# Reordering of the attention-phase loop on ScalarE and VectorE: GELU and gating tiles, transposes of the second norm, value splitting and token sums

A Trainium2 kernel in raw Bass, reviewed for correctness before it was run.

## The reference

~~~python
import numpy as np
import jax
import jax.numpy as jnp
def _softmax(x, axis=-1):
    return jax.nn.softmax(x, axis=axis)
def _gelu(x):
    return jax.nn.gelu(x, approximate=True)
def _silu(x):
    return jax.nn.silu(x)
def _sigmoid(x):
    return jax.nn.sigmoid(x)
def _layernorm(x, axis=-1, eps=1e-05):
    m = jnp.mean(x, axis=axis, keepdims=True)
    v = jnp.var(x, axis=axis, keepdims=True)
    return (x - m) / jnp.sqrt(v + eps)
def _scatter_add(tgt, idx, src, axis=0):
    return tgt.at[idx].add(src)
def _segment_sum(src, seg, n):
    return jax.ops.segment_sum(src, seg, n)
kernel_name = 'mk_seq_preln_d1_jaxref_r4_a655c6'
def setup_inputs(seed: int=0):
    np.random.seed(seed)
    _w = jnp.asarray
    def _L0_attn_setup():
        import jax, jax.numpy as jnp
        import numpy as np
        DIM = 512
        HEAD_DIM = 128
        NH = DIM // HEAD_DIM
        CHUNK = 128
        def _forward(x, Wq, bq, Wk, bk, Wv, bv, Wbeta, bbeta, Walpha, balpha):
            B, T, D = x.shape
            H, S, C = (NH, HEAD_DIM, CHUNK)
            q = (x @ Wq + bq).reshape(B, T, H, S)
            k = (x @ Wk + bk).reshape(B, T, H, S)
            v = (x @ Wv + bv).reshape(B, T, H, S)
            k = k / jnp.maximum(jnp.linalg.norm(k, axis=-1, keepdims=True), 1e-12)
            alpha_val = jax.nn.sigmoid(x @ Walpha + balpha).reshape(B, T, H, 1)
            beta = jax.nn.softplus(x @ Wbeta + bbeta).reshape(B, T, H, 1)
            pad = -T % C
            def padt(t):
                return jnp.pad(t, ((0, 0), (0, pad), (0, 0), (0, 0))) if pad else t
            qp, kp, vp = (padt(q), padt(k), padt(v))
            ap, bp = (padt(alpha_val), padt(beta))
            Tp = T + pad
            n = Tp // C
            def ch(t):
                return t.reshape(B, n, C, H, t.shape[-1]).transpose(0, 1, 3, 2, 4)
            qc, kc, vc, bc = (ch(qp), ch(kp), ch(vp), ch(bp))
            cla = jnp.cumsum(jnp.log(ch(ap) + 1e-06), axis=3)
            decay = jnp.exp(cla - jnp.swapaxes(cla, -1, -2))
            causal = jnp.tril(jnp.ones((C, C), dtype=bool))
            decay = jnp.where(causal, decay, 0.0)
            attn = jnp.einsum('bnhcd,bnhed->bnhce', qc, kc) * jnp.swapaxes(bc, -1, -2) * decay
            y_local = jnp.einsum('bnhce,bnhed->bnhcd', attn, vc)
            chunk_decay = jnp.exp(cla)
            cla_end = cla[:, :, :, -1:, :]
            total_decay = jnp.exp(cla_end)
            decay_to_end = jnp.exp(cla_end - cla)
            kw = kc * bc * decay_to_end
            delta = jnp.einsum('bnhcd,bnhce->bnhde', vc, kw)
            state0 = jnp.zeros((B, H, S, S), x.dtype)
            def step(state, inp):
                q_i, yloc_i, cd_i, td_i, d_i = inp
                y_glob = jnp.einsum('bhce,bhde->bhcd', q_i, state) * cd_i
                new_state = state * td_i + d_i
                return (new_state, y_glob + yloc_i)
            xs = (jnp.moveaxis(qc, 1, 0), jnp.moveaxis(y_local, 1, 0), jnp.moveaxis(chunk_decay, 1, 0), jnp.moveaxis(total_decay, 1, 0), jnp.moveaxis(delta, 1, 0))
            final_state, y_chunks = jax.lax.scan(step, state0, xs)
            y = jnp.moveaxis(y_chunks, 0, 1)
            y = y.transpose(0, 1, 3, 2, 4).reshape(B, Tp, D)[:, :T, :]
            surprise = jnp.linalg.norm(y_local, axis=-1).mean(axis=-1)
            surprise = surprise.reshape(B, -1, 1).mean(axis=1, keepdims=True)
            return (y, final_state, surprise, alpha_val)
        def _reference_tuple_inner(x, Wq, bq, Wk, bk, Wv, bv, Wbeta, bbeta, Walpha, balpha):
            return _forward(x, Wq, bq, Wk, bk, Wv, bv, Wbeta, bbeta, Walpha, balpha)
        key = jax.random.key(seed)
        ks = jax.random.split(key, 6)
        B, T = (2, 1024)
        s = 1.0 / np.sqrt(DIM)
        def lin(k, out_dim):
            k1, k2 = jax.random.split(k)
            W = jax.random.uniform(k1, (DIM, out_dim), minval=-s, maxval=s, dtype=jnp.float32)
            b = jax.random.uniform(k2, (out_dim,), minval=-s, maxval=s, dtype=jnp.float32)
            return (W, b)
        Wq, bq = lin(ks[0], NH * HEAD_DIM)
        Wk, bk = lin(ks[1], NH * HEAD_DIM)
        Wv, bv = lin(ks[2], NH * HEAD_DIM)
        Wbeta, bbeta = lin(ks[3], NH)
        Walpha, _ = lin(ks[4], NH)
        balpha = jnp.full((NH,), 2.0, dtype=jnp.float32)
        x = jax.random.normal(ks[5], (B, T, DIM), dtype=jnp.float32)
        return {'x': x, 'Wq': Wq, 'bq': bq, 'Wk': Wk, 'bk': bk, 'Wv': Wv, 'bv': bv, 'Wbeta': Wbeta, 'bbeta': bbeta, 'Walpha': Walpha, 'balpha': balpha}
    _L0_attn_in = _L0_attn_setup()
    def _L0_ffn_setup():
        import jax, jax.numpy as jnp
        import numpy as np
        BLOCK_SIZE = 32
        HIDDEN_SIZE = 512
        MLP_DIM = 4096
        NVFP4_LUT = jnp.array([0.0, 0.5, 1.0, 1.5, 2.0, 3.0, 4.0, 6.0, 0.0, -0.5, -1.0, -1.5, -2.0, -3.0, -4.0, -6.0], dtype=jnp.float32)
        def dequant_nvfp4(W_packed, scales, block=BLOCK_SIZE):
            N = W_packed.shape[0]
            low = W_packed & 15
            high = W_packed >> 4 & 15
            idx = jnp.stack([low, high], axis=-1).reshape(N, -1)
            vals = NVFP4_LUT[idx]
            K = vals.shape[1]
            vals = vals.reshape(N, K // block, block) * scales[:, :, None]
            return vals.reshape(N, K)
        key = jax.random.key(seed)
        ks = jax.random.split(key, 7)
        x = jax.random.normal(ks[0], (4, 32, HIDDEN_SIZE), dtype=jnp.float32)
        gate_W_packed = jax.random.randint(ks[1], (MLP_DIM, HIDDEN_SIZE // 2), 0, 64, dtype=jnp.int32)
        gate_scales = jax.random.uniform(ks[2], (MLP_DIM, HIDDEN_SIZE // BLOCK_SIZE), dtype=jnp.float32) * 0.1 + 0.001
        up_W_packed = jax.random.randint(ks[3], (MLP_DIM, HIDDEN_SIZE // 2), 0, 64, dtype=jnp.int32)
        up_scales = jax.random.uniform(ks[4], (MLP_DIM, HIDDEN_SIZE // BLOCK_SIZE), dtype=jnp.float32) * 0.1 + 0.001
        down_W_packed = jax.random.randint(ks[5], (HIDDEN_SIZE, MLP_DIM // 2), 0, 64, dtype=jnp.int32)
        down_scales = jax.random.uniform(ks[6], (HIDDEN_SIZE, MLP_DIM // BLOCK_SIZE), dtype=jnp.float32) * 0.1 + 0.001
        return {'x': x, 'gate_W_packed': gate_W_packed, 'gate_scales': gate_scales, 'up_W_packed': up_W_packed, 'up_scales': up_scales, 'down_W_packed': down_W_packed, 'down_scales': down_scales}
    _L0_ffn_in = _L0_ffn_setup()
    _d = {'L0_attn_x': _L0_attn_in['x'], 'L0_attn_Wq': _L0_attn_in['Wq'], 'L0_attn_bq': _L0_attn_in['bq'], 'L0_attn_Wk': _L0_attn_in['Wk'], 'L0_attn_bk': _L0_attn_in['bk'], 'L0_attn_Wv': _L0_attn_in['Wv'], 'L0_attn_bv': _L0_attn_in['bv'], 'L0_attn_Wbeta': _L0_attn_in['Wbeta'], 'L0_attn_bbeta': _L0_attn_in['bbeta'], 'L0_attn_Walpha': _L0_attn_in['Walpha'], 'L0_attn_balpha': _L0_attn_in['balpha'], 'L0_ffn_gate_W_packed': _L0_ffn_in['gate_W_packed'], 'L0_ffn_gate_scales': _L0_ffn_in['gate_scales'], 'L0_ffn_up_W_packed': _L0_ffn_in['up_W_packed'], 'L0_ffn_up_scales': _L0_ffn_in['up_scales'], 'L0_ffn_down_W_packed': _L0_ffn_in['down_W_packed'], 'L0_ffn_down_scales': _L0_ffn_in['down_scales']}
    _x0 = _d['L0_attn_x']
    _d['L0_attn_x'] = jax.random.normal(jax.random.fold_in(jax.random.key(seed), 1), (4, 512, 512), dtype=_x0.dtype)
    del _x0
    return _d
def reference(L0_attn_x, L0_attn_Wq, L0_attn_bq, L0_attn_Wk, L0_attn_bk, L0_attn_Wv, L0_attn_bv, L0_attn_Wbeta, L0_attn_bbeta, L0_attn_Walpha, L0_attn_balpha, L0_ffn_gate_W_packed, L0_ffn_gate_scales, L0_ffn_up_W_packed, L0_ffn_up_scales, L0_ffn_down_W_packed, L0_ffn_down_scales):
    def _L0_attn_ref(x, Wq, bq, Wk, bk, Wv, bv, Wbeta, bbeta, Walpha, balpha):
        import jax, jax.numpy as jnp
        import numpy as np
        DIM = 512
        HEAD_DIM = 128
        NH = DIM // HEAD_DIM
        CHUNK = 128
        def _forward(x, Wq, bq, Wk, bk, Wv, bv, Wbeta, bbeta, Walpha, balpha):
            B, T, D = x.shape
            H, S, C = (NH, HEAD_DIM, CHUNK)
            q = (x @ Wq + bq).reshape(B, T, H, S)
            k = (x @ Wk + bk).reshape(B, T, H, S)
            v = (x @ Wv + bv).reshape(B, T, H, S)
            k = k / jnp.maximum(jnp.linalg.norm(k, axis=-1, keepdims=True), 1e-12)
            alpha_val = jax.nn.sigmoid(x @ Walpha + balpha).reshape(B, T, H, 1)
            beta = jax.nn.softplus(x @ Wbeta + bbeta).reshape(B, T, H, 1)
            pad = -T % C
            def padt(t):
                return jnp.pad(t, ((0, 0), (0, pad), (0, 0), (0, 0))) if pad else t
            qp, kp, vp = (padt(q), padt(k), padt(v))
            ap, bp = (padt(alpha_val), padt(beta))
            Tp = T + pad
            n = Tp // C
            def ch(t):
                return t.reshape(B, n, C, H, t.shape[-1]).transpose(0, 1, 3, 2, 4)
            qc, kc, vc, bc = (ch(qp), ch(kp), ch(vp), ch(bp))
            cla = jnp.cumsum(jnp.log(ch(ap) + 1e-06), axis=3)
            decay = jnp.exp(cla - jnp.swapaxes(cla, -1, -2))
            causal = jnp.tril(jnp.ones((C, C), dtype=bool))
            decay = jnp.where(causal, decay, 0.0)
            attn = jnp.einsum('bnhcd,bnhed->bnhce', qc, kc) * jnp.swapaxes(bc, -1, -2) * decay
            y_local = jnp.einsum('bnhce,bnhed->bnhcd', attn, vc)
            chunk_decay = jnp.exp(cla)
            cla_end = cla[:, :, :, -1:, :]
            total_decay = jnp.exp(cla_end)
            decay_to_end = jnp.exp(cla_end - cla)
            kw = kc * bc * decay_to_end
            delta = jnp.einsum('bnhcd,bnhce->bnhde', vc, kw)
            state0 = jnp.zeros((B, H, S, S), x.dtype)
            def step(state, inp):
                q_i, yloc_i, cd_i, td_i, d_i = inp
                y_glob = jnp.einsum('bhce,bhde->bhcd', q_i, state) * cd_i
                new_state = state * td_i + d_i
                return (new_state, y_glob + yloc_i)
            xs = (jnp.moveaxis(qc, 1, 0), jnp.moveaxis(y_local, 1, 0), jnp.moveaxis(chunk_decay, 1, 0), jnp.moveaxis(total_decay, 1, 0), jnp.moveaxis(delta, 1, 0))
            final_state, y_chunks = jax.lax.scan(step, state0, xs)
            y = jnp.moveaxis(y_chunks, 0, 1)
            y = y.transpose(0, 1, 3, 2, 4).reshape(B, Tp, D)[:, :T, :]
            surprise = jnp.linalg.norm(y_local, axis=-1).mean(axis=-1)
            surprise = surprise.reshape(B, -1, 1).mean(axis=1, keepdims=True)
            return (y, final_state, surprise, alpha_val)
        def _reference_tuple_inner(x, Wq, bq, Wk, bk, Wv, bv, Wbeta, bbeta, Walpha, balpha):
            return _forward(x, Wq, bq, Wk, bk, Wv, bv, Wbeta, bbeta, Walpha, balpha)
        return _reference_tuple_inner(x, Wq, bq, Wk, bk, Wv, bv, Wbeta, bbeta, Walpha, balpha)[0]
    def _L0_ffn_ref(x, gate_W_packed, gate_scales, up_W_packed, up_scales, down_W_packed, down_scales):
        import jax, jax.numpy as jnp
        import numpy as np
        BLOCK_SIZE = 32
        HIDDEN_SIZE = 512
        MLP_DIM = 4096
        NVFP4_LUT = jnp.array([0.0, 0.5, 1.0, 1.5, 2.0, 3.0, 4.0, 6.0, 0.0, -0.5, -1.0, -1.5, -2.0, -3.0, -4.0, -6.0], dtype=jnp.float32)
        def dequant_nvfp4(W_packed, scales, block=BLOCK_SIZE):
            N = W_packed.shape[0]
            low = W_packed & 15
            high = W_packed >> 4 & 15
            idx = jnp.stack([low, high], axis=-1).reshape(N, -1)
            vals = NVFP4_LUT[idx]
            K = vals.shape[1]
            vals = vals.reshape(N, K // block, block) * scales[:, :, None]
            return vals.reshape(N, K)
        B, S, H = x.shape
        xt = x.reshape(B * S, H)
        Wg = dequant_nvfp4(gate_W_packed, gate_scales)
        Wu = dequant_nvfp4(up_W_packed, up_scales)
        Wd = dequant_nvfp4(down_W_packed, down_scales)
        gate = jnp.einsum('th,nh->tn', xt, Wg)
        up = jnp.einsum('th,nh->tn', xt, Wu)
        gelu = jnp.tanh(0.7978845608028654 * (gate + 0.044715 * gate ** 3)) * gate * 0.5 + gate * 0.5
        inter = gelu * up
        out = jnp.einsum('tn,hn->th', inter, Wd)
        return out.reshape(B, S, H)
    x = L0_attn_x
    x = x + _L0_attn_ref(_layernorm(x, axis=-1), L0_attn_Wq, L0_attn_bq, L0_attn_Wk, L0_attn_bk, L0_attn_Wv, L0_attn_bv, L0_attn_Wbeta, L0_attn_bbeta, L0_attn_Walpha, L0_attn_balpha)
    x = x + _L0_ffn_ref(_layernorm(x, axis=-1), L0_ffn_gate_W_packed, L0_ffn_gate_scales, L0_ffn_up_W_packed, L0_ffn_up_scales, L0_ffn_down_W_packed, L0_ffn_down_scales)
    return x
_drawn_inputs = setup_inputs
def setup_inputs(seed=0):
    import zlib
    import numpy as np
    out = dict(_drawn_inputs(seed))
    spreads = {'L0_attn_balpha': (2.0, 0.2)}
    factors = {'L0_attn_bbeta': 6.467}
    for name, (base, spread) in spreads.items():
        noise = np.random.default_rng([zlib.crc32(name.encode()), seed]).standard_normal(out[name].shape)
        drawn = base * np.exp(spread * noise) if base else spread * noise
        out[name] = jnp.asarray(drawn.astype(out[name].dtype))
    for name, factor in factors.items():
        out[name] = (out[name] * factor).astype(out[name].dtype)
    return out
~~~

## The kernel before

This version passed the check below.

Parts that the change does not touch are left out, as marked.

~~~python
from contextlib import ExitStack
import concourse.bass as bass
from concourse import mybir
F32 = mybir.dt.float32
F16 = mybir.dt.float16
I32 = mybir.dt.int32
ALU = mybir.AluOpType
ACT = mybir.ActivationFunctionType
NT = 16
NG = 8
NI = NG * 16
XS = 2.0 ** 9
QS = 2.0 ** 10
WS = 2.0 ** 8
IS = 2.0 ** -2
LS = 2.0 ** 8
CODE = WS * 2.0 ** 14
VS = 2.0 ** 4
KS = 2.0 ** 6
AS = 2.0 ** 2
RS = 2.0 ** 4
SS = 2.0 ** -6
SPLIT = 8
# ... lines 24 to 30 left out
class Banks:
    def __init__(self, ring):
        self.ring, self.turn, self.freed = ring, 0, {bank: [] for bank in range(8)}
    def take(self, pe, *free):
        bank = self.ring[self.turn % len(self.ring)]
        self.turn += 1
        for sem, value in self.freed[bank]:
            pe.wait_ge(sem, value)
        self.freed[bank] = free
        return bank
KQ = [(kind, h) for h in range(4) for kind in "kq"]
QKV_EARLY = dict(zip((4, 5, 6, 7, 9, 11, 13, 15), [(kind, 0, h) for kind in "kq" for h in range(4)]))
QKV_FIRST = [("k", 1, 2), ("q", 1, 2), ("k", 1, 3), ("q", 1, 3)]
XP = [(0, 0), (1, 0), (0, 1)]
WORDER = {2: 0, 1: 4, 0: 8}
LA, BETA, CD, TD, W2B = 0, 5, 6, 7, 8
GS = 1.0 / (XS * WS)
def fills(T):
# ... lines 49 to 52 left out
    if T == 0:
        out.insert(0, ("k", 1, 1))
    elif T + 3 < NT:
        out.append(("v", (T + 3) // 4, (T + 3) % 4))
    return out
SEVEN = tuple(range(8, 31))
SEVEN_PAIRS = tuple(m for n in SEVEN for m in (2 * n, 2 * n + 1))
IN_TURN = ("P1", "P2", "P5", "P6", "P3", "P7", "P4")
DEQUANTED = (0, 1, 4, 5, 8, 9)
APART = 6
# ... lines 63 to 68 left out
ILO = {}
for _i in sorted((i for i in range(NI) if i // 4 not in SEVEN), key=nth):
    ILO[_i] = 1 + sum(on_pool(j) == on_pool(_i) for j in ILO)
PRODUCT = {name: n + 1 for n, name in enumerate(("P1", "P5", "P2", "P6", "P7", "P4", "P3"))}
COMBINED = {name: n + 1 for n, name in enumerate(("C11", "C22", "C12"))}
PIECES = {name: n + 1 for n, name in enumerate(("C22", "C21", "even"))}
# ... lines 75 to 84 left out
def pair_base(kind, m, each):
    return each * (2 * (m - 8) + (kind == "up"))
LAST = 46
def plain(k):
# ... lines 89 to 91 left out
WHI, WLO = {}, {}
for _k in range(48):
    _hi, _lo = (max([0, *(pair[1] for pair in d.values())]) for d in (WHI, WLO))
    if plain(_k):
        WHI[_k], WLO[_k] = (_hi + 1, _hi + 2), (_lo + 1, _lo + 2)
    elif second(_k):
        WHI[_k] = (_hi + 1, _hi + 2)
    else:
# ... lines 100 to 104 left out
FINISHED = {finished_in(k): k for k in range(10, 48)}
# ... lines 106 to 114 left out
def block_kernel(nc, x, wqkv, bqk, bv, wab, bab, codes, scales, out, cla, kept):
    with ExitStack() as ctx:
        def sb(name, shape, dt):
            return ctx.enter_context(nc.sbuf_tensor(name, shape, dt))
        def sem(name):
            return ctx.enter_context(nc.semaphore(name))
        X1 = sb("X1", [128, NT, 512], F32)
        XT = sb("XT", [128, 2, 4, NT * 128], F16)
        WR0 = sb("WR0", [128, 2, 12, 512], F16)
        WR1 = sb("WR1", [128, 2, 12, 512], F16)
        REG = sb("REG", [128, 2, 2, 2048], F32)
# ... lines 126 to 160 left out
        WRX = bigA[:, :].bitcast(F16).rearrange("p (g a s k n) -> p g a s k n", g=2, a=2, s=3, k=2)
        GX = [two(bigD[:, 0:512].bitcast(F16)), two(bigD[:, 512:1024].bitcast(F16))]
        GX = [[two(half_set[:, a, :]) for a in range(2)] for half_set in GX]
# ... lines 164 to 170 left out
        WDX = [[sides(E3[:, 0:512]), sides(E3[:, 512:1024]), XT[:, :, 0:2, 1792:2048]],
               [sides(E2[:, 1024:1536]), sides(E2[:, 1536:2048]), sides(tb[:, :])]]
        raw, scl = [load[:, j, :] for j in (0, 2)], [load[:, j, :].bitcast(F32) for j in (1, 3)]
        vals = {"gate": two(load[:, 2:4, :].rearrange("p a n -> p (a n)").bitcast(F32)), "up": two(bigB[:, 1024:2048])}
        def wide(kind, g, a, j):
            if kind == "up":
                return WRX[:, g % 2, a, j]
            if kind == "down":
# ... lines 179 to 182 left out
        TB = [REG[:, b % 2, b // 2, :].bitcast(F16).rearrange("p (a t k n) -> p a t k n", a=2, t=4, k=2)
              for b in range(4)]
        WR = [WR0, WR1]
        def sums_in(buf, at):
            return [buf[:, q // 2, at + 2 * (q % 2):at + 2 * (q % 2) + 2, :].bitcast(F32) for q in range(4)]
        R = [sums_in(WR1, 8), [two(REG[:, 1, 1, 512 * q:512 * q + 512]) for q in range(4)],
# ... lines 189 to 200 left out
        PS = [ctx.enter_context(nc.psum_tensor(f"ps{i}", [128, 512], F32)) for i in range(8)]
# ... lines 202 to 233 left out
        def X1_of(n, half, odd):
            rows_ = X1[:, row(n, 2 * half):row(n, 2 * half) + 2, :]
            return rows_.rearrange("p t (u e n) -> p t u e n", u=2, e=2)[:, :, :, odd, :]
        def pair(i):
            return (PS[4], PS[5]) if i > 10 and i % 2 else (PS[2], PS[3])
        def half_bank(kind, name):
# ... lines 240 to 259 left out
        s_setup = sem("s_setup")
        s_stat = {tag: sem(f"s_stat_{tag}") for tag in ("n1", "n2")}
        s_rstd = {tag: sem(f"s_rstd_{tag}") for tag in ("n1", "n2")}
        s_xh = {tag: sem(f"s_xh_{tag}") for tag in ("n1", "n2")}
        s_turn = {tag: sem(f"s_turn_{tag}") for tag in ("n1", "n2")}
        s_hi = {tag: sem(f"s_hi_{tag}") for tag in ("n1", "n2")}
        s_lo = {tag: sem(f"s_lo_{tag}") for tag in ("n1", "n2")}
        s_logit, s_wabh, s_wab, s_wqh, s_wql = (sem(n) for n in ("s_logit", "s_wabh", "s_wab", "s_wqh", "s_wql"))
        s_mm = {kind: sem(f"s_mm_{kind}") for kind in "qkv"}
# ... lines 269 to 280 left out
        s_state, s_yla, s_x1 = (sem(n) for n in ("s_state", "s_yla", "s_x1"))
        s_gu = {kind: sem(f"s_mm_{kind}") for kind in ("gate", "up")}
        s_gelu, s_inter = sem("s_gelu"), sem("s_inter")
        s_ihi, s_ilov, s_ilop, s_dn, s_ev = (sem(n) for n in ("s_ihi", "s_ilov", "s_ilop", "s_dn", "s_ev"))
# ... lines 285 to 310 left out
        def _(eng):
            pe = Waits(eng)
            def turn(tag, T):
                s = T % 2
                pe.wait_ge(s_xh[tag], T + 1)
# ... lines 316 to 318 left out
                for kt in range(4):
                    if tag == "n2":
                        src = xh[:, s, 256 * (kt // 2) + kt % 2:256 * (kt // 2) + 256:2]
                    else:
# ... lines 323 to 483 left out
            def upgate(i):
                g, b, j = i // 16, (i % 16) // 4, i % 4
                buf = WR[g % 2]
                pg, pu = pair(i)
                if i == 11:
                    pe.wait_ge(s_attn, NT)
                    for sm5, value in banks.freed[5]:
                        pe.wait_ge(sm5, value)
                elif i >= 12:
                    pe.wait_ge(s_inter, i - 1)
                elif i >= 1:
                    pe.wait_ge(s_inter, i)
                pe.wait_ge(s_hi["n2"], 4 * b + 4)
                pe.wait_ge(s_lo["n2"], 4 * b + 4)
                for o, bank, kind in ((0, pg, "gate"), (4, pu, "up")):
                    for c in range(2):
                        for nib in range(2):
                            weights(6 * g + o // 2 + c, nib)
                    n = 0
                    for kt in range(4):
                        for xp, wp in XP:
                            mm = eng.matmul(bank[:, :], buf[:, wp, o + kt, 128 * j:128 * j + 128],
                                            XT[:, xp, kt, 512 * b:512 * b + 512], start=(n == 0), stop=(n == 11))
                            n += 1
                    mm.then_inc(s_gu[kind], 1)
            def products(kind, m, n, tt):
                g, b, u = m // 8, m % 8 // 2, m % 2
# ... lines 511 to 513 left out
                if m == 8:
                    pe.wait_ge(s_inter, 15 if kind == "gate" else 16)
                    if kind == "up":
                        for sm0, value in (*banks.freed[0], *banks.freed[1]):
                            pe.wait_ge(sm0, value)
                elif kind == "gate":
                    pe.wait_ge(s_gelu, piece(m - 1, "C21"))
                else:
# ... lines 522 to 545 left out
                product("P5", left(0, o0), sums(0))
                if kind == "up":
                    pe.wait_ge(s_comb, pair_base("gate", m, 3) + COMBINED["C11"])
                elif m > 8:
                    pe.wait_ge(s_comb, pair_base("up", m - 1, 3) + COMBINED["C11"])
                else:
                    pe.wait_ge(s_inter, 16)
# ... lines 553 to 606 left out
            def seven_first(kind, m, n):
                if m % 2 == 0 and kind == "gate":
                    seven(n, "P1", us=(0,))
                    seven(n, "P2", us=(0,))
                elif m % 2 == 0:
                    seven(n, "P5")
                elif kind == "gate":
                    seven(n, "P3")
                else:
                    seven(n, "P4", (0,))
            def seven_second(kind, m, n):
                if m % 2 == 0 and kind == "gate":
                    seven(n, "P1", us=(1,))
                    seven(n, "P2", us=(1,))
                elif m % 2 == 0:
                    seven(n, "P6")
                elif kind == "gate":
                    seven(n, "P7")
                else:
# ... lines 626 to 661 left out
            warm(19)
            turn("n1", 0)
            warm(3)
            turn("n1", 1)
            values([0, 1], lambda: turn("n1", 2))
            values([2], lambda: turn("n1", 3))
            values([3], lambda: None)
            for T in range(4, NT):
                if T in QKV_EARLY:
                    qkv(*QKV_EARLY[T])
                turn("n1", T)
                logits(T - 4)
            qkv("q", 1, 0)
# ... lines 675 to 679 left out
            for T in range(NT):
                i, fill = T - APART, fills(T)
                head(T)
                for f in fill:
# ... lines 684 to 689 left out
                if i >= 0:
                    upgate(i)
                    if T >= 14:
                        down(1, T - 14)
                    turn("n2", T - 1)
                    mid(T)
                else:
                    mid(T)
                    if T >= 1:
                        turn("n2", T - 1)
            freed7.extend(banks.freed[7])
            banks.ring = [0, 1, 6]
            banks.turn = 0
            banks.freed[7] = [(s_dq, 60)]
            for i in range(NT - APART, 16):
                upgate(i)
                if i == 11:
                    turn("n2", NT - 1)
                    down(1, 2)
                    down(1, 3)
# ... lines 710 to 712 left out
            banks.ring = [6, 7]
            banks.turn = 0
            for m in range(8, NI // 2):
                n = m // 2 - 1
                products("gate", m, n, 2 * m % 4)
                products("up", m, n, 2 * m % 4 + 1)
            banks.freed[6], banks.freed[7] = [(s_out7, seventh(SEVEN[-1], "P4"))], [(s_out7, seventh(SEVEN[-1], "P3"))]
            banks.ring = [7, 2, 3, 6]
            banks.turn = 0
            pe.wait_ge(s_gelu, piece(NI // 2 - 1, "C21"))
            pe.wait_ge(s_comb, pair_base("gate", NI // 2 - 1, 3) + COMBINED["C12"])
# ... lines 724 to 730 left out
        def _(eng):
            ac = Waits(eng)
            def turn(tag, T):
                ac.wait_ge(s_turn[tag], T + 1)
                eng.copy(XT[:, 0, :, 128 * T:128 * T + 128], h4(PS[bank_of[tag, T]][:, :])).then_inc(s_hi[tag], 1)
# ... lines 736 to 739 left out
            def project(kind, b, h):
                if kind == "q":
# ... lines 742 to 751 left out
                    eng.activation(qT[:, b % 2, h, :], PS[bank_of["q", b, h]][:, :], ACT.Identity,
                                   bias=bqk_s[:, h:h + 1], scale=1.0 / (XS * QS)).then_inc(s_qkv["q"], 1)
                elif kind == "k" and b == 0:
                    ac.wait_ge(s_const, 64)
                    ac.wait_ge(s_mm["k"], h + 1)
                    eng.activation(kT[:, 0, h, :], PS[bank_of["k", 0, h]][:, :], ACT.Identity,
                                   bias=bqk_s[:, 4 + h:5 + h], scale=1.0 / (XS * QS)).then_inc(s_k0, 1)
                elif kind == "k" and b >= 2:
                    ac.wait_ge(s_full["k"], 4 * b + h - 7)
                    eng.copy(kh[b % 2][:, 0, h, :], PS[bank_of["k", b, h]][:, :]).then_inc(s_part["k"], 1)
# ... lines 762 to 801 left out
            def norms_of_k(T):
# ... lines 803 to 811 left out
                sq.then_inc(s_ss, 1)
            def gelu(i, pg, at=0):
                if i // 2 - 1 in SEVEN_PAIRS:
                    ac.wait_ge(s_olo, operand(i // 2 - 1, "o"))
                    ac.wait_ge(s_dsum, 3 * (i // 2 - 1 - SEVEN_PAIRS[0]) + 3)
                elif i >= 2:
                    ac.wait_ge(*ilo(i - 2))
                eng.activation(fw[:, i % 2, at:at + pg.shape[1]], pg, ACT.Gelu_apprx_tanh, scale=GS).then_inc(s_gelu, 1)
            def inter_high(i):
                n = i // 4
                ac.wait_ge(s_inter, whole(i))
                before = {1: 0, 4: 1}[n] if n in (1, 4) else (n - 2 if n > 4 else -1)
                if n > SEVEN[-1]:
                    ac.wait_ge(s_prod, pair_base("up", 55, 7) + 7)
                elif before >= 0:
                    ac.wait_ge(s_dn, 4 * before + 4)
                if n == 2:
# ... lines 829 to 841 left out
            def sums_high(m):
                for part in ("T01", "T23"):
                    ac.wait_ge(s_dsum, 3 * (m - SEVEN_PAIRS[0]) + 3)
                    eng.copy(part_of(m, 0, part), part_from(part)).then_inc(s_ohi, 1)
            def act_tile(i):
                ac.wait_ge(s_gu["gate"], i + 1)
                gelu(i, pair(i)[0][:, :])
                inter_high(i)
            def dq_mul(k):
                g, buf = k // 6, WR[k // 6 % 2]
# ... lines 852 to 861 left out
            def dq_first(k):
                base, buf = k % 6 * 2, WR[k // 6 % 2]
                ac.wait_ge(s_dq, 6 * k + 6)
                if k == 6:
                    ac.wait_ge(s_mm["v"], 16)
                elif k == 8:
                    ac.wait_ge(s_dn, 12)
                else:
# ... lines 870 to 885 left out
            def dq_sums(k, first=0, last=4):
                g, base = k // 6, k % 6 // 2 * 4
                kind = ("gate", "up", "down")[base // 4]
                a11, a21, a12 = tiles(floats(k), 0), tiles(floats(k), 1), tiles(wf2, 0)
                def high(j):
# ... lines 891 to 896 left out
                if k == LAST + 1:
                    ac.wait_ge(s_prod, pair_base("up", 55, 7) + 7)
                if k == 7:
                    ac.wait_ge(s_turn["n2"], NT)
                if k == 13:
                    ac.wait_ge(s_tlo, 12)
                for j in range(first, last):
                    ac.wait_ge(s_chain, 4 * (pair_count(k) - 1) + j + 1)
                    eng.copy(parts[j][1], parts[j][0]).then_inc(s_shi, 1)
            def token_sums(b, first=0, last=4):
                ac.wait_ge(s_T, 4 * b + 4)
                ac.wait_ge(s_yg, 9 if b == 0 else 12)
                if b == 3:
                    ac.wait_ge(s_tlo, 8)
                for t, q in list(enumerate((0, 3, 1, 2)))[first:last]:
                    eng.copy(TB[b][:, 0, t], R[b][q]).then_inc(s_thi, 1)
            def snapshot(kind, m, name):
                v = vals[kind]
                start = {"P1": v[:, 0, 0:256], "P6": v[:, 0, 256:512], "P7": v[:, 1, 256:512]}[name]
                if m == 8:
                    if kind == "gate":
                        ac.wait_ge(s_dq, 60)
                    else:
                        ac.wait_ge(s_yl, NT)
                        ac.wait_ge(s_dl, 12)
                else:
                    ac.wait_ge(s_gelu if kind == "gate" else s_inter, piece(m - 1, "even"))
                ac.wait_ge(s_prod, pair_base(kind, m, 7) + PRODUCT[name])
                eng.copy(start, half_bank(kind, name)).then_inc(s_snap, 1)
            weights_high(2, [0, 1])
            turn("n1", 0)
            weights_high(2, [2, 3])
            turn("n1", 1)
            turn("n1", 2)
            weights_high(1, [0])
            turn("n1", 3)
            weights_high(1, [1, 2, 3])
            ac.wait_ge(s_const, 64)
            eng.mul(wab_h[:, 0, :, :], wab_f[:, :, :], QS).then_inc(s_wabh, 1)
            for T in range(4, NT):
                if T - 1 in QKV_EARLY:
                    project(*QKV_EARLY[T - 1])
                if T == 5:
                    weights_high(0, range(4))
                turn("n1", T)
            project(*QKV_EARLY[NT - 1])
            gates()
            project("q", 1, 0)
            decay(0)
            project("q", 1, 1)
            dk = 0
            for T in range(NT):
                fill = fills(T)
                norms_of_k(T)
                if T + 1 < NT:
                    decay(T + 1)
                if T > SPLIT and T % 4:
                    state_high(T - 1)
                if T >= SPLIT:
                    keys_high(T)
                for f in fill:
                    project(*f)
                if T >= SPLIT:
                    attention_high(T)
                if SPLIT <= T + 3 < NT:
                    value_high(T + 3)
                if T >= APART:
                    act_tile(T - APART)
                if T >= 1:
                    turn("n2", T - 1)
                if T in DEQUANTED:
                    dequant(dk)
                    dk += 1
                if T == 15:
                    token_sums(0)
            act_tile(10)
            dequant(6)
            act_tile(11)
            turn("n2", NT - 1)
            dequant(7)
            dq_sums(7, 0, 2)
            act_tile(12)
            dq_sums(7, 2, 4)
            dequant(8)
            ac.wait_ge(s_gu["gate"], 14)
            gelu(13, pair(13)[0][:, :])
            dequant(9)
            inter_high(13)
            dq_sums(9, 0, 2)
            token_sums(1)
            for i in (14, 15):
                ac.wait_ge(s_gu["gate"], i + 1)
                gelu(i, pair(i)[0][:, :])
            inter_high(14)
            dq_sums(9, 2, 4)
            inter_high(15)
            for m in range(8, NI // 2):
                oo, ee = 2 * m + 1, 2 * m
                done, g, summed = pair_base("gate", m, 3), m // 8, second_before(m)
                snapshot("gate", m, "P1")
                if m - 1 in SEVEN_PAIRS:
                    operands_high(m - 1)
                elif m > 8:
                    inter_high(oo - 2)
                    inter_high(ee - 2)
                snapshot("gate", m, "P6")
                snapshot("gate", m, "P7")
                if m - 1 in SEVEN_PAIRS:
                    sums_high(m - 1)
                ac.wait_ge(s_comb, done + COMBINED["C22"])
                gelu(oo, vals["gate"][:, 1, 256:512], 256)
                ac.wait_ge(s_prod, pair_base("gate", m, 7) + PRODUCT["P4"])
                gelu(oo, half_bank("gate", "P4"))
                if summed:
                    dq_sums(summed, 0, 2)
                elif m >= 12 and m in FINISHED:
                    dequant(FINISHED[m])
                snapshot("up", m, "P1")
                ac.wait_ge(s_comb, done + COMBINED["C12"])
                gelu(ee, vals["gate"][:, 0, :])
                if m in (10, 12):
                    token_sums(m // 2 - 3, 0, 2)
                snapshot("up", m, "P6")
                if m in (10, 12):
                    token_sums(m // 2 - 3, 2, 4)
                if summed:
                    dq_sums(summed, 2, 3)
                snapshot("up", m, "P7")
                if summed:
                    dq_sums(summed, 3, 4)
                if m < 12 or m % 8 == 7 and m in FINISHED:
                    dequant(FINISHED[m])
            inter_high(NI - 1)
            inter_high(NI - 2)
        @block.vector
        def _(eng):
# ... lines 1033 to 1042 left out
            def apply(tag, T):
                s = T % 2
                dv.wait_ge(s_rstd[tag], 2 * T + 2)
                if T >= 2:
                    dv.wait_ge(s_turn[tag], T - 1)
                elif tag == "n2":
                    dv.wait_ge(s_turn["n1"], NT - 1 + T)
                eng.tensor_scalar(xh[:, s, :], X1[:, T, :], mv[:, s, 0:1], rs[:, s, 1:2], ALU.subtract,
                                  ALU.mult).then_inc(s_xh[tag], 1)
            def turn_low(tag, T):
                hi, lo = (XT[:, a, :, 128 * T:128 * T + 128] for a in range(2))
                dv.wait_ge(s_hi[tag], T + 1)
# ... lines 1055 to 1061 left out
            def project(kind, b, h):
                f, done = 1.0 / (XS * QS), 4 * b + h + 1
                if kind == "v":
# ... lines 1065 to 1072 left out
                    else:
                        dv.wait_ge(s_bvb, 1)
                        eng.scalar_tensor_tensor(bank, bank, f * VS, bvb[:, :], ALU.mult, ALU.add).then_inc(s_value, 1)
                elif kind == "k" and b >= 1:
                    dv.wait_ge(s_const, 64)
                    dv.wait_ge(s_mm["k"], done)
# ... lines 1079 to 1091 left out
            def state_low(T):
                n = 3 * (T // 4) + T % 4
                dv.wait_ge(s_part["state"], n - 5)
                eng.scalar_tensor_tensor(st_h[:, 1, :], st_f, SS, st_h[:, 0, :], ALU.mult,
                                         ALU.subtract).then_inc(s_state, 1)
            def value_low(T):
                dv.wait_ge(s_vhi, T - SPLIT + 1)
                eng.tensor_tensor(vvh[T % 4][:, 1, :], PS[bank_of["v", T // 4, T % 4]][:, :], vvh[T % 4][:, 0, :],
# ... lines 1100 to 1180 left out
            def mid(T):
# ... lines 1182 to 1210 left out
                if c >= 1:
# ... lines 1212 to 1218 left out
                    last.then_inc(s_x1, 1)
                stats("n2", T)
            def inter(i, pu, done, at=0):
                w = fw[:, i % 2, at:at + pu.shape[1]]
                dv.wait_ge(s_gelu, done)
                eng.scalar_tensor_tensor(w, w, GS * IS, pu, ALU.mult, ALU.mult).then_inc(s_inter, 1)
            def inter_low(i):
                if not on_pool(i):
                    ih = slot(i)
                    dv.wait_ge(s_ihi, nth(i))
                    eng.tensor_tensor(ih[:, 1, :], fw[:, i % 2, :], ih[:, 0, :], ALU.subtract).then_inc(s_ilov, 1)
            def act_tile(i):
                dv.wait_ge(s_gu["up"], i + 1)
                inter(i, pair(i)[1][:, :], i + 1)
                inter_low(i)
            def filled(n):
                if n >= 6:
                    dv.wait_ge(s_fill[n % 2], 16 * ((n - 6) // 2 + 1))
            def gather(n, tt):
                T = row(n, tt)
# ... lines 1239 to 1283 left out
            def dq_finish(k):
# ... lines 1285 to 1287 left out
                if second(k):
                    dv.wait_ge(s_wlo, WLO[k - 1][1])
                    if k == 7:
                        dv.wait_ge(s_turn["n2"], NT)
                    dv.wait_ge(s_wsum, pair_count(k) - 1)
                elif k in (12, 14):
                    dv.wait_ge(s_kept[1], 16)
                    dv.wait_ge(s_wlo, WLO[11][1])
                    dv.wait_ge(s_wsum, 2)
                elif k > 14:
                    dv.wait_ge(s_wsum, pair_count(k) - 2)
                elif k and second(k - 1):
                    dv.wait_ge(s_wsum, pair_count(k - 1))
                for nib in range(2):
                    if 0 < k < 12 and not second(k) and not second(k - 1):
                        dv.wait_ge(s_wlo, WLO[k - 1][nib])
                    eng.scalar_tensor_tensor(dst[:, nib, :], codes_in(k).bitcast(F16)[:, nib::2], CODE, scl[s],
                                             ALU.mult, ALU.mult).then_inc(s_dq, 1)
            def token_sums(b, first=0, last=4):
                dv.wait_ge(s_R, 4 * b + 4)
                steps = ((0, 1, 0), (1, 3, 1), (3, 3, 0), (2, 2, 3))
# ... lines 1309 to 1321 left out
            apply("n1", 1)
            turn_low("n1", 0)
            stats("n1", 2)
            turn_low("n1", 1)
            weights_low(2, [0])
            apply("n1", 2)
            weights_low(2, [1, 2, 3])
            stats("n1", 3)
            turn_low("n1", 2)
            apply("n1", 3)
            project("v", 0, 0)
            weights_low(1, [0])
            turn_low("n1", 3)
            project("v", 0, 1)
            weights_low(1, [1, 2, 3])
# ... lines 1337 to 1339 left out
                                     ALU.subtract).then_inc(s_wab, 1)
            stats("n1", 4)
            for T in range(4, NT):
                if T + 1 < NT:
                    stats("n1", T + 1)
                apply("n1", T)
                if T < 6:
                    project("v", 0, T - 2)
                if 5 <= T < 8:
                    weights_low(0, [[0, 1], [2], [3]][T - 5])
                if T > 5:
                    turn_low("n1", T - 2)
            turn_low("n1", NT - 2)
            turn_low("n1", NT - 1)
            gates()
            project("k", 1, 0)
            eng.tensor_scalar(bqr[:, :], bqk_s[:, :], RS, None, ALU.mult).then_inc(s_bqr, 1)
            dq_bits(0)
            dk = 0
            for T in range(NT):
                i, fill = T - APART, fills(T)
                split_k = [f for f in fill if f[0] == "k" and f[1] >= 2]
                weigh_keys(T)
                if T > SPLIT and T % 4:
                    state_low(T - 1)
                for f in split_k:
                    project(*f)
                if T == 0:
                    weigh(T)
                if T == 1:
                    weigh(T)
                if T in DEQUANTED:
                    dq_finish(dk)
                    dk += 1
                if T >= 2:
                    weigh(T)
                if T >= 1:
                    apply("n2", T - 1)
                if T >= SPLIT:
                    keys_low(T)
                for f in split_k:
                    project_low(*f)
                if T >= SPLIT:
                    attention_low(T)
                for f in fill:
                    if f not in split_k:
                        project_low(*f)
                        project(*f)
                if T == 4:
                    eng.tensor_scalar(bvb[:, :], bvb[:, :], VS, None, ALU.mult).then_inc(s_bvb, 1)
                if SPLIT <= T + 3 < NT:
                    value_low(T + 3)
                if T == 10:
                    for tt in range(4):
                        gather(0, tt)
                if i >= 0:
                    act_tile(i)
                    if T >= 14:
                        gather(1, T - 14)
                    turn_low("n2", T - 1)
                    mid(T)
                else:
                    mid(T)
                    if T >= 1:
                        turn_low("n2", T - 1)
                if T + 1 in DEQUANTED:
                    dq_bits(dk)
                if T == 13:
                    token_sums(0, 0, 2)
                if T == 14:
                    token_sums(0, 2, 4)
            dq_bits(6)
            apply("n2", NT - 1)
            dq_finish(6)
            act_tile(10)
            dq_bits(7)
            act_tile(11)
            turn_low("n2", NT - 1)
            dq_finish(7)
            gather(1, 2)
            gather(1, 3)
            dq_bits(8)
            act_tile(12)
            gather(2, 0)
            gather(2, 1)
            dq_finish(8)
            dq_bits(9)
            gather(2, 2)
            gather(2, 3)
            dq_finish(9)
            token_sums(1)
            for i in range(13, 16):
                act_tile(i)
            for m in range(8, NI // 2):
                oo, ee, n = 2 * m + 1, 2 * m, m // 2 - 1
                done = pair_base("up", m, 3)
                combine("gate", m, "C11")
                combine("gate", m, "C22")
                if m >= 12 and m in FINISHED:
                    dq_finish(FINISHED[m])
                if n in SEVEN:
                    for name in (("P1", "P2"), ("P3", "P7"))[m % 2]:
                        into_rows(n, name)
                else:
                    gather(n, 2 * m % 4)
                if m in (9, 11):
                    token_sums(m // 2 - 2, 0, 2)
                if m in (10, 12):
                    token_sums(m // 2 - 3, 2, 4)
                combine("gate", m, "C12")
                if m < 12:
                    dq_bits(FINISHED[m])
                elif m + 1 in FINISHED:
                    dq_bits(FINISHED[m + 1])
                combine("up", m, "C11")
                if m < 12:
                    dq_finish(FINISHED[m])
                if n in SEVEN and m % 2 == 0:
                    into_rows(n, "P5")
                combine("up", m, "C22")
                dv.wait_ge(s_comb, done + COMBINED["C22"])
                inter(oo, vals["up"][:, 1, 256:512], piece(m, "C22"), 256)
                dv.wait_ge(s_prod, pair_base("up", m, 7) + PRODUCT["P4"])
                inter(oo, half_bank("up", "P4"), piece(m, "C21"))
                if n in SEVEN:
                    into_rows(n, ("P6", "P4")[m % 2])
                else:
                    gather(n, 2 * m % 4 + 1)
                combine("up", m, "C12")
                dv.wait_ge(s_comb, done + COMBINED["C12"])
                inter(ee, vals["up"][:, 0, :], piece(m, "even"))
                if m in SEVEN_PAIRS:
                    operand_sums(m)
            inter_low(NI - 1)
            inter_low(NI - 2)
            for j in range(3):
                gather(NI // 4 - 1, j)
# ... lines 1477 to 1485 left out
        def _(eng):
# ... lines 1487 to 1519 left out
            def head(T):
# ... lines 1521 to 1537 left out
                if T >= 1:
                    norm_scale("n2", T - 1)
            def inter_low(i):
                if on_pool(i):
                    ih = slot(i)
# ... lines 1543 to 1549 left out
            def dequant(k):
                base, buf = k % 6 * 2, WR[k // 6 % 2]
                if plain(k):
                    for nib in range(2):
                        pl.wait_ge(s_whi, WHI[k][nib])
                        eng.tensor_tensor(buf[:, 1, base + nib, :], floats(k)[:, nib, :], buf[:, 0, base + nib, :],
                                          ALU.subtract).then_inc(s_wlo, 1)
                elif second(k):
                    for nib in range(2):
                        pl.wait_ge(s_whi, WHI[k][nib])
# ... lines 1560 to 1589 left out
            def dq_sums(k):
                g, base = k // 6, k % 6 // 2 * 4
                kind = ("gate", "up", "down")[base // 4]
                a11, a21, a12 = tiles(floats(k), 0), tiles(floats(k), 1), tiles(wf2, 0)
                def split(j):
# ... lines 1595 to 1601 left out
                last.then_inc(s_wsum, 1)
            def token_sums(b):
                quad = [(0, 0), (0, 256), (2, 0), (2, 256)]
                pl.wait_ge(s_hi["n2"], 4 * b + 4)
                pl.wait_ge(s_lo["n2"], 4 * b + 4)
                if b == 0:
                    pl.wait_ge(s_mm["v"], NT)
                elif b == 1:
                    pl.wait_ge(s_attn, NT)
                elif b == 2:
                    pl.wait_ge(s_gu["up"], 16)
                else:
                    pl.wait_ge(s_dn, 16)
# ... lines 1615 to 1641 left out
            for T in range(NT):
# ... lines 1643 to 1645 left out
                if T + 2 < NT:
                    decay_rows(T + 2)
                if T >= APART:
                    inter_low(T - APART)
                if T in DEQUANTED:
                    dequant(dk)
                    dk += 1
                if T == 13:
                    token_sums(0)
                if T == 15:
                    token_low(0)
            norm_scale("n2", NT - 1)
            inter_low(10)
            dequant(6)
            dq_difference(7)
            dequant(7)
            dq_chain(7)
            dq_sums(7)
            token_sums(1)
            dequant(8)
            dq_difference(9)
# ... lines 1667 to 1670 left out
            for m in range(8, NI // 2):
                summed, k, c = second_before(m), FINISHED.get(m), m % 8
                if m - 1 in SEVEN_PAIRS:
                    operands_low(m - 1, ("e", "o", "T01", "T23"))
                elif m > 8:
                    inter_low(2 * m - 1)
                    inter_low(2 * m - 2)
                if m == 10:
                    token_sums(3)
                    token_low(2)
                if m == 13:
                    token_low(3)
                if m == 8:
                    token_sums(2)
                if summed:
                    if c != 7:
                        dq_last_sum(summed)
                    dq_sums(summed)
                if k and not second(k):
                    dequant(k)
                    if c in (2, 5):
                        dq_difference(k + 1)
                elif k and k > 11:
                    if c == 0:
                        dq_difference(k)
                    dq_first_sums(k)
                    dequant(k)
                    if c == 6:
                        dq_last_sum(k)
            inter_low(NI - 1)
            inter_low(NI - 2)
        @block.sync
        def _(eng):
# ... lines 1704 to 1780 left out
            for m in range(8, NI // 2):
                n = m // 2 - 1
                if m < 12:
                    load_codes(m + 3)
                    load_scales(m + 3)
                elif m in FINISHED and FINISHED[m] < 47:
                    load_scales(FINISHED[m] + 1)
                if m % 2 == 0 and 4 <= n - 1 < 30:
# ... lines 1789 to 1791 left out
                if m == 9:
                    sp.wait_ge(s_ev, 16)
                    eng.dma_start(kept[3], X1[:, 12:16, :]).then_inc(s_kept[1], 16)
                elif m % 2 and n < 30:
                    store_rows(n)
            for T in range(8, NT - 1):
# ... lines 1798 to 1808 left out
def kernel(**inputs):
# ... lines 1810 to 1834 left out
    args = [nc.dram_tensor(k, v.shape, mybir.dt.from_np(v.dtype), kind="ExternalInput").ap() for k, v in arrays.items()]
    out = nc.dram_tensor("y", (2048, 512), F32, kind="ExternalOutput").ap()
    cla = nc.dram_tensor("cla", (8192,), F32).ap()
    kept = nc.dram_tensor("kept", (4, 128, 4, 512), F32).ap()
# ... lines 1839 to 1842 left out
~~~

## The change

The change shortens the path that TensorE waits on while the feed-forward tiles overlap the attention chunks. From chunk `APART` on, ScalarE runs the GELU and the copy of the transposed second-norm tile before it splits the values and writes the high half of the gated tile. VectorE likewise multiplies by the up tile and finishes the transpose before `value_low` and `inter_low`. The last two token sums of block 0 move into chunk 15, around that chunk's gating work.

~~~diff
--- before.py
+++ after.py
@@ -957,13 +957,17 @@
                 for f in fill:
                     project(*f)
                 if T >= SPLIT:
                     attention_high(T)
+                if T >= APART:
+                    ac.wait_ge(s_gu["gate"], T - APART + 1)
+                    gelu(T - APART, pair(T - APART)[0][:, :])
+                    turn("n2", T - 1)
                 if SPLIT <= T + 3 < NT:
                     value_high(T + 3)
                 if T >= APART:
-                    act_tile(T - APART)
-                if T >= 1:
+                    inter_high(T - APART)
+                elif T >= 1:
                     turn("n2", T - 1)
                 if T in DEQUANTED:
                     dequant(dk)
                     dk += 1
@@ -1386,29 +1390,35 @@
                         project_low(*f)
                         project(*f)
                 if T == 4:
                     eng.tensor_scalar(bvb[:, :], bvb[:, :], VS, None, ALU.mult).then_inc(s_bvb, 1)
-                if SPLIT <= T + 3 < NT:
-                    value_low(T + 3)
                 if T == 10:
                     for tt in range(4):
                         gather(0, tt)
+                if T == 15:
+                    token_sums(0, 2, 3)
                 if i >= 0:
-                    act_tile(i)
+                    dv.wait_ge(s_gu["up"], i + 1)
+                    inter(i, pair(i)[1][:, :], i + 1)
+                    turn_low("n2", T - 1)
+                    if T + 3 < NT:
+                        value_low(T + 3)
+                    inter_low(i)
                     if T >= 14:
                         gather(1, T - 14)
-                    turn_low("n2", T - 1)
+                    if T == 15:
+                        token_sums(0, 3, 4)
                     mid(T)
                 else:
+                    if T + 3 >= SPLIT:
+                        value_low(T + 3)
                     mid(T)
                     if T >= 1:
                         turn_low("n2", T - 1)
                 if T + 1 in DEQUANTED:
                     dq_bits(dk)
                 if T == 13:
                     token_sums(0, 0, 2)
-                if T == 14:
-                    token_sums(0, 2, 4)
             dq_bits(6)
             apply("n2", NT - 1)
             dq_finish(6)
             act_tile(10)
~~~

## The check

The check is the build for the chip, then a run in the instruction-level simulator with its race detector on. The run must end, and the outputs must be finite and agree with the reference within bounds. The ways it can end:

A. it passes
B. a data race: two accesses to the same memory (SBUF, PSUM or DRAM) that nothing orders, a PSUM bank conflict among them
C. a semaphore race: a wait that different increments can meet, or an increment or clear that is not ordered with a wait and can change what the wait sees
D. deadlock or hang: instructions wait on each other for ever, whether the build finds the cycle, the simulator stops, or the run times out
E. NaN or inf turns up in an output or on the way
F. wrong values: finite, but they differ from the reference by more than the check allows
G. a read of memory that was never written or still holds another tile's data, or an access out of bounds
H. the build refuses the kernel: no space, an operand or instruction that the hardware rules do not allow, or a check of the builder such as low-precision accumulation
I. the chip stops the program with an error

## The review, before the run

**Orders at chunk T >= 6 after the change.**
- TensorE (unchanged): `head(T)`, fills, left-out lines, `upgate(i)`, `down(1, ..)` at T >= 14, `turn("n2", T - 1)`, `mid(T)`.
- ScalarE: `gelu(i)`, `turn("n2", T - 1)`, `value_high(T + 3)`, `inter_high(i)`.
- VectorE: `project` of the fills, `gather(0, tt)` at T = 10, `inter(i)`, `turn_low("n2", T - 1)`, `value_low(T + 3)`, `inter_low(i)`.

**Value banks against the ring (least trust).** `value_low(T)` reads `PS[bank_of["v", T // 4, T % 4]]`. The bank of v(T+3) is therefore held until that instruction ends, and `Banks.take` makes the next taker wait for it. `value_high` and `value_low` now come after the transpose on both engines. TensorE must therefore not need that bank before or at `turn("n2", T - 1)`.

In most chunks v is the last fill and `turn` is the next visible take, so any ring of two or more banks is safe.

T = 10 differs. VectorE runs `gather(0, tt)` for four tiles after the fills and before `inter(4)`. The matching `down(0, 0..3)` must be in the left-out lines after `for f in fill:`, since no other part of the loop has room for it. Each is a [128, 512] fp32 output, a whole bank. The takes after v(13) are then d0, d1, d2, d3 and turn(n2, 9), which is five.

The ring has at most five banks. `pair(i)` owns 2 and 3 for i <= 10. Bank 4 looks dedicated to attention, because `upgate(11)` waits `s_attn` for it while it waits `banks.freed[5]` for bank 5. That leaves {0, 1, 5, 6, 7}.

- Ring of five: turn(n2, 9) gets v(13)'s bank and waits for `value_low(13)`. On VectorE that follows `turn_low("n2", 9)`, which waits `s_hi["n2"]` >= 10. ScalarE raises that count only after `s_turn` >= 10, which comes from the blocked TensorE turn. This is a cycle.
- Ring of three or four: a `down(0, tt)` gets the bank first. `value_low(13)` now follows `gather(0, 3)` on VectorE, and `value_high(13)` follows `gelu(4)`, which needs `upgate(4)`. This is also a cycle.

The old code was safe. `value_low` stood before the T = 10 gathers, and `value_high` stood before `act_tile`. Only a ring of six or more banks, or a different place for `down(0, ..)`, closes this suspicion, and no visible line shows either.

**Value trips.** ScalarE still runs `value_high` for tiles 8 to 15. VectorE runs tile 8 at T = 5 in the else branch and tiles 9 to 15 at T = 6 to 12. That is eight each, in the same order, so `s_vhi, T - SPLIT + 1` still matches.

**Gated tiles.** `gelu(i)` waits `ilo(i - 2)` before it reuses `fw[:, i % 2]`. `inter(i)` waits `s_gelu`, `inter_high(i)` waits `s_inter`, and `inter_low(i)` waits `s_ihi`. The order of i on each engine is unchanged, so the counts hold. `upgate(i)` waits `s_inter` >= i before it rewrites banks 2 and 3, which covers both readers.

**Transpose data.** Writes into `XT` follow `s_turn`, which TensorE raises after its earlier projections. The low half follows `s_hi`. `upgate` waits both `s_hi` and `s_lo` to 4b + 4. Tile 4 needs 8, and T = 8 completed that.

**Token sums.** Slices 0:2 at T = 13, then 2:3 and 3:4 at T = 15, cover the four steps once and in order. ScalarE waits `s_T` >= 4 at the end of T = 15. VectorE reaches the last step without needing anything ScalarE does after that wait. `R[0]` lies in `WR1[8:12]`, and the dequantisation inside this loop (k = 0 to 5) writes `WR0`.

**`gather(1, T - 14)` after `turn_low`.** `turn` directly follows one `down` on TensorE, so it takes a different bank. No value fill remains by then.

**Numerics, shapes, build.** The operands and arithmetic are the same, with no new tile or dtype. No read of unwritten data appears, since the high halves still precede the low halves.

Chances: A 0.31, B 0.04, C 0.02, D 0.58, E 0.01, F 0.02, G 0.01, H 0.01, I 0.00.

Forecast: D

## The result

The version deadlocked.

~~~text
DeadlockException: Deadlock detected!
simulate(): machine quiescent with 42 timeline(s) still parked — deadlock:
  core 0 I-10478: parked on SemWait { wait: SyncWait { sync_type: semaphore, id: 129, ant_name: Some("s_turn_n2"), wait_mode: sem_ge_imm, wait_value: Some(10), wait_reg: None }, receive_overhead_ns: 8 }
  core 0 I-10480: parked on DeviceAcquire { device: Engine { engine: Activation, component: WAIT_STAGE }, role: OTHER, parts: DeviceParts { mask: 65535, mode: 0 } }
  core 0 I-10482: parked on DeviceAcquire { device: Engine { engine: Activation, component: WAIT_STAGE }, role: OTHER, parts: DeviceParts { mask: 65535, mode: 0 } }
  core 0 I-13142: parked on SemWait { wait: SyncWait { sync_type: semaphore, id: 131, ant_name: Some("s_hi_n2"), wait_mode: sem_ge_imm, wait_value: Some(10), wait_reg: None }, receive_overhead_ns: 7 }
  core 0 I-13144: parked on DeviceAcquire { device: Engine { engine: DVE, component: WAIT_STAGE }, role: OTHER, parts: DeviceParts { mask: 65535, mode: 0 } }
  core 0 I-13146: parked on DeviceAcquire { device: Engine { engine: DVE, component: WAIT_STAGE }, role: OTHER, parts: DeviceParts { mask: 65535, mode: 0 } }
  core 0 I-13148: parked on DeviceAcquire { device: Engine { engine: DVE, component: WAIT_STAGE }, role: OTHER, parts: DeviceParts { mask: 65535, mode: 0 } }
  core 0 I-1506: parked on DeviceAcquire { device: Engine { engine: PE, component: WAIT_STAGE }, role: OTHER, parts: DeviceParts { mask: 65535, mode: 0 } }
  core 0 I-1506: parked on SemWait { wait: SyncWait { sync_type: semaphore, id: 144, ant_name: Some("s_v"), wait_mode: sem_ge_imm, wait_value: Some(14), wait_reg: None }, receive_overhead_ns: 29 }
  core 0 I-1507: parked on DeviceAcquire { device: Engine { engine: PE, component: WAIT_STAGE }, role: OTHER, parts: DeviceParts { mask: 65535, mode: 0 } }
  core 0 I-1508: parked on DeviceAcquire { device: Engine { engine: PE, component: WAIT_STAGE }, role: OTHER, parts: DeviceParts { mask: 65535, mode: 0 } }
  core 0 I-1509: parked on DeviceAcquire { device: Engine { engine: PE, component: WAIT_STAGE }, role: OTHER, parts: DeviceParts { mask: 65535, mode: 0 } }
  core 0 I-1511: parked on DeviceAcquire { device: Engine { engine: PE, component: WAIT_STAGE }, role: OTHER, parts: DeviceParts { mask: 65535, mode: 0 } }
  core 0 I-1512: parked on DeviceAcquire { device: Engine { engine: PE, component: WAIT_STAGE }, role: OTHER, parts: DeviceParts { mask: 65535, mode: 0 } }
  core 0 I-1513: parked on DeviceAcquire { device: Engine { engine: PE, component: WAIT_STAGE }, role: OTHER, parts: DeviceParts { mask: 65535, mode: 0 } }
[cut]
~~~

## The repair

A later version passed the same check. Against the failing version:

~~~diff
--- before.py
+++ after.py
@@ -955,25 +955,24 @@
                 if T >= SPLIT:
                     keys_high(T)
                 for f in fill:
                     project(*f)
                 if T >= SPLIT:
                     attention_high(T)
                 if T >= APART:
                     ac.wait_ge(s_gu["gate"], T - APART + 1)
                     gelu(T - APART, pair(T - APART)[0][:, :])
-                    turn("n2", T - 1)
                 if SPLIT <= T + 3 < NT:
                     value_high(T + 3)
+                if T >= 1:
+                    turn("n2", T - 1)
                 if T >= APART:
                     inter_high(T - APART)
-                elif T >= 1:
-                    turn("n2", T - 1)
                 if T in DEQUANTED:
                     dequant(dk)
                     dk += 1
                 if T == 15:
                     token_sums(0)
             act_tile(10)
             dequant(6)
             act_tile(11)
             turn("n2", NT - 1)
@@ -1393,21 +1392,21 @@
                     eng.tensor_scalar(bvb[:, :], bvb[:, :], VS, None, ALU.mult).then_inc(s_bvb, 1)
                 if T == 10:
                     for tt in range(4):
                         gather(0, tt)
                 if T == 15:
                     token_sums(0, 2, 3)
                 if i >= 0:
                     dv.wait_ge(s_gu["up"], i + 1)
                     inter(i, pair(i)[1][:, :], i + 1)
-                    turn_low("n2", T - 1)
                     if T + 3 < NT:
                         value_low(T + 3)
+                    turn_low("n2", T - 1)
                     inter_low(i)
                     if T >= 14:
                         gather(1, T - 14)
                     if T == 15:
                         token_sums(0, 3, 4)
                     mid(T)
                 else:
                     if T + 3 >= SPLIT:
                         value_low(T + 3)
~~~

## Which parts matter

Each of these was run through the same check:

- only the part of the repair at lines 964 to 970 (from `turn("n2", T - 1)`) of the failing version: deadlocked, as before
- only the part of the repair at lines 1402 to 1405 (from `turn_low("n2", T - 1)`) of the failing version: deadlocked, as before

## Why

**Which trip.** The parked waits name chunk T = 10. On ScalarE, `turn(tag, T)` waits `ac.wait_ge(s_turn[tag], T + 1)`, so `s_turn_n2` at 10 is `turn("n2", 9)`, called with `T - 1` at T = 10. On VectorE, `turn_low` waits `dv.wait_ge(s_hi[tag], T + 1)`, so `s_hi_n2` at 10 is `turn_low("n2", 9)` in the same chunk.

**Where TensorE stands.** Before they parked, ScalarE had passed `gelu(4)` and VectorE `inter(4)`, where i = 10 - 6 = 4. VectorE passed `dv.wait_ge(s_gu["up"], i + 1)`, so `upgate(4)` is done. `s_turn_n2` has not reached 10, so `turn("n2", 9)` is not done. TensorE's code at T = 10 has nothing between the two, because `down(1, T - 14)` needs T >= 14. Its wait, `s_v` at 14, therefore stands in `turn("n2", 9)`.

**What it waits for.** `Banks.take` waits on what frees a bank's last user. Counting value tiles from zero, the fourteenth is tile 13, the one chunk 10 handles as T + 3. The line of `value_low` that increments is left out, so tying `s_v` to `value_low(13)` is inference; the repair supports it.

**The code order after the change.**
- TensorE: the fill v(13), `upgate(4)`, `turn("n2", 9)` (waiter on v(13)'s bank).
- ScalarE: `gelu(4)`, `turn("n2", 9)` (waiter on TensorE's transpose), `value_high(13)`.
- VectorE: four gathers, `inter(4)`, `turn_low("n2", 9)` (waiter on ScalarE's copy), `value_low(13)` (the release).

**The cycle.** TensorE waits for `value_low(13)`. That stands behind `turn_low("n2", 9)`, which waits for ScalarE's copy, which waits for TensorE's transpose. There is a second path. `value_low(13)` waits `s_vhi, T - SPLIT + 1`, which is 6. By its name and its pairing, that count comes from `value_high(13)`, which stands behind ScalarE's parked `turn`.

Before the change, `value_high` preceded the gating tile on ScalarE, and `value_low` preceded the gathers on VectorE. Both also preceded the transposes.

**The repair.** It puts `turn("n2", T - 1)` after `value_high(T + 3)` on ScalarE, and `turn_low("n2", T - 1)` after `value_low(T + 3)` on VectorE. The release then no longer depends on the transpose it must unblock. This cures the fault, since it removes both edges and leaves every wait in place.

Both moves are needed, and the runs of parts show it: each alone deadlocked. With only the ScalarE move, VectorE still parks before `value_low(13)`. With only the VectorE move, `value_low(13)` still waits for a `value_high(13)` that ScalarE cannot reach. That is derived from the code; the parked waits of those two runs are not shown.

**What has nothing to do with it.** The repair keeps the moved `token_sums`, `gelu` before `value_high`, `inter` before `value_low`, `value_low` after the gathers of T = 10, and `inter_high` and `inter_low` after the transposes. The repaired version passed with all of these.

**Not settled.** The ring of banks in this loop and the takes between v(13) and `turn("n2", 9)` are left out. With `s_v` read as above, the message shows that the bank came round to `turn` at T = 10, and that T = 6 to 9 got through. It does not show which takes made the difference; the four `down(0, ..)` outputs are the likely ones.

## On a chip

It would hang on a chip too: the three engines hold semaphore waits that only one another's later instructions can satisfy, and each runs these in program order. The Trainium skill, page "Debugging Trainium Hangs", lists an unsatisfiable set of semaphore waits as a cause of a hang. No chip run is shown.

## The review in hindsight

The review forecast D and named the chunk, the tile and the engines. The deciding step was "turn(n2, 9) gets v(13)'s bank and waits for `value_low(13)`", followed through `turn_low("n2", 9)` and `s_hi["n2"]` to ScalarE's `s_turn` >= 10. The parked waits show these same thresholds, with `s_v` at 14 on TensorE. The count of bank takes at T = 10 made that trip the suspect, and in the run T = 6 to 9 got through.

The second branch, "Ring of three or four: a `down(0, tt)` gets the bank first", follows from its condition, but that case did not arise. VectorE was already past the gathers when it parked, and the repaired version keeps `value_low(13)` after `gather(0, 3)` and `value_high(13)` after `gelu(4)` and passes. The ring's size, which decided between the branches, stood in lines left out.

## What to carry to other kernels

When an instruction that frees a PSUM bank is moved later on its engine, list every wait that now stands in front of it. Then check that none of them needs, directly or through another engine, the next taker of that bank or anything behind that taker on TensorE. Count bank takes for each trip, since extra takes in one trip can bring the bank round to an operation that is safe in all the others. Where two engines release a bank in sequence, check the order on both: here repairing either one alone still deadlocked.
